# A change to a kernel

A Trainium2 kernel in Tile for eight cores. Each change is traced through the code before it is run; then its result is given, and at the end why.

## The inputs

From the reference program:

~~~python
kernel_name = 'mk_cond_seq_d2_seqx_r4_7568c9'
~~~

The reference program's inputs, by name, type and shape, before any split over the cores:

~~~text
x: bfloat16 [128, 64, 256]
cond_1024: bfloat16 [128, 256]
L0_cond_mat_qkv_w: bfloat16 [768, 256]
L0_cond_q_bias: bfloat16 [256]
L0_cond_v_bias: bfloat16 [256]
L0_cond_scale_mul: bfloat16 [1, 16, 1, 1]
L0_cond_proj_w: bfloat16 [256, 256]
L0_cond_proj_b: bfloat16 [256]
L0_cond_ada_w: bfloat16 [1536, 256]
L0_cond_ada_b: bfloat16 [1536]
L0_cond_fc1_w: bfloat16 [1024, 256]
L0_cond_fc1_b: bfloat16 [1024]
L0_cond_fc2_w: bfloat16 [256, 1024]
L0_cond_fc2_b: bfloat16 [256]
L1_cond_norm_g: bfloat16 [256]
L1_cond_norm_b: bfloat16 [256]
L1_cond_Wq: bfloat16 [256, 256]
L1_cond_bq: bfloat16 [256]
L1_cond_Wk: bfloat16 [256, 256]
L1_cond_bk: bfloat16 [256]
L1_cond_Wv: bfloat16 [256, 256]
L1_cond_bv: bfloat16 [256]
L1_cond_emb_W: bfloat16 [256, 512]
L1_cond_emb_b: bfloat16 [512]
L1_cond_sn_g: bfloat16 [256]
L1_cond_sn_b: bfloat16 [256]
L1_cond_out_W: bfloat16 [256, 256]
L1_cond_out_b: bfloat16 [256]
~~~

## The kernel

This version passes the check below.

~~~python
import math
from contextlib import ExitStack, nullcontext
import concourse.bass as bass
import concourse.tile as tile
from concourse import mybir
from concourse.libnrt import PhysicalAddress, get_dma_mask_from_physical, logical_to_physical_core_id
BF = mybir.dt.bfloat16
F32 = mybir.dt.float32
AF = mybir.ActivationFunctionType
OP = mybir.AluOpType
AX = mybir.AxisListType
ET = mybir.EngineType
NT = 8
NCH = 4
LAG = 2
TPC = 2
CT = 256
def input_shard_spec():
    ax = ("core_a", "core_b", "hbm")
    return {"x": (ax, None, None), "cond_1024": (ax, None)}
def kernel(tc, ins, outs):
    nc = tc.nc
    out = outs[0]
    V, S, G, PE = nc.vector, nc.scalar, nc.gpsimd, nc.tensor
    groups = [list(range(8))]
    with ExitStack() as es:
        cst = es.enter_context(tc.tile_pool(name="cst", bufs=1))
        wk = es.enter_context(tc.tile_pool(name="wk", bufs=3))
        ps_a = es.enter_context(tc.tile_pool(name="ps_a", bufs=3, space=bass.MemoryType.PSUM))
        ps_y = es.enter_context(tc.tile_pool(name="ps_y", bufs=4, space=bass.MemoryType.PSUM))
        ps_b = es.enter_context(tc.tile_pool(name="ps_b", bufs=1, space=bass.MemoryType.PSUM))
        dr = es.enter_context(tc.tile_pool(name="dr", bufs=1, space=bass.MemoryType.DRAM))
        def C(shape, dt, name):
            return cst.tile(shape, dt, name=name)
        def W(shape, dt, name, tag=None, bufs=None):
            return wk.tile(shape, dt, name=name, tag=tag or name, **({"bufs": bufs} if bufs else {}))
        def PA(shape, dt, name):
            return ps_a.tile(shape, dt, name=name, tag="A")
        def PY(shape, dt, name):
            return ps_y.tile(shape, dt, name=name, tag="Y")
        def PB(shape, dt, name):
            return ps_b.tile(shape, dt, name=name, tag="B")
        S.preload_act_table_set("natural_log_exp_and_others")
        startup = tc.manual_schedule(engines={ET.PE, ET.DVE, ET.Activation, ET.Pool})
        startup.__enter__()
        ident = C([128, 128], BF, "ident")
        G.memset(ident[:], 0.0)
        G.affine_select(out=ident[:], in_=ident[:], compare_op=OP.not_equal, fill=1.0, base=0,
                        pattern=[[-1, 128]], channel_multiplier=1)
        nhalf = C([128, NT], F32, "nhalf")
        G.memset(nhalf[:], -0.5)
        ones = C([128, 256], BF, "ones")
        V.memset(ones[:], 0.0)
        V.memset(ones[0:1, :], 1.0)
        x_sb = C([128, NT, 256], BF, "x_sb")
        xv = ins["x"][:, :, :].rearrange("s l c -> (s l) c").rearrange("(t p) c -> p t c", p=128)
        cond_sb = C([16, 256], BF, "cond_sb")
        adaT = C([128, 2, 1536], BF, "adaT")
        qkvT = C([128, 2, 768], BF, "qkvT")
        projT = C([128, 2, 256], BF, "projT")
        fc1T = C([128, 2, 1024], BF, "fc1T")
        fc2T = C([128, 8, 256], BF, "fc2T")
        ada_w = ins["L0_cond_ada_w"]
        def row(name, n, eng):
            t = C([1, n], BF, "r_" + name)
            eng.dma_start(out=t[:], in_=ins[name][:].unsqueeze(0))
            return t
        nc.scalar.dma_start(out=cond_sb[:], in_=ins["cond_1024"][:, :])
        nc.sync.dma_start(out=x_sb[:, 0:2], in_=xv[:, 0:2])
        nc.sync.dma_start_transpose(out=adaT[:, :, 512:1280], in_=ada_w[512:1280, :])
        nc.sync.dma_start_transpose(out=qkvT[:], in_=ins["L0_cond_mat_qkv_w"][:, :])
        adab = row("L0_cond_ada_b", 1536, nc.scalar)
        qb = row("L0_cond_q_bias", 256, nc.scalar)
        smr = C([1, 16], BF, "smr")
        nc.scalar.dma_start(out=smr[:], in_=ins["L0_cond_scale_mul"][:, :, :, :].rearrange("a h b c -> a (h b c)"))
        nc.sync.dma_start(out=x_sb[:, 2:8], in_=xv[:, 2:8])
        nc.sync.dma_start_transpose(out=adaT[:, :, 0:512], in_=ada_w[0:512, :])
        vbias = row("L0_cond_v_bias", 256, nc.scalar)
        projb = row("L0_cond_proj_b", 256, nc.scalar)
        nc.sync.dma_start_transpose(out=projT[:], in_=ins["L0_cond_proj_w"][:, :])
        nc.sync.dma_start_transpose(out=adaT[:, :, 1280:1536], in_=ada_w[1280:1536, :])
        fc1b = row("L0_cond_fc1_b", 1024, nc.sync)
        W1 = C([128, 2, 768], BF, "W1")
        for i, n in enumerate(("L1_cond_Wq", "L1_cond_Wk", "L1_cond_Wv")):
            nc.sync.dma_start(out=W1[:, :, 256 * i:256 * i + 256], in_=ins[n][:, :].rearrange("(k p) o -> p k o", p=128))
        vb_col = C([4, 256], BF, "vb_col")
        for i, n in enumerate(("L1_cond_norm_g", "L1_cond_norm_b", "L1_cond_sn_g", "L1_cond_sn_b")):
            nc.sync.dma_start(out=vb_col[i:i + 1, :], in_=ins[n][:].unsqueeze(0))
        bq = row("L1_cond_bq", 256, nc.sync)
        bv = row("L1_cond_bv", 256, nc.sync)
        nc.sync.dma_start_transpose(out=fc1T[:], in_=ins["L0_cond_fc1_w"][:, :])
        nc.sync.dma_start_transpose(out=fc2T[:], in_=ins["L0_cond_fc2_w"][:, :])
        embW = C([128, 2, 512], BF, "embW")
        nc.sync.dma_start(out=embW[:], in_=ins["L1_cond_emb_W"][:, :].rearrange("(k p) o -> p k o", p=128))
        embb = row("L1_cond_emb_b", 512, nc.sync)
        outW = C([128, 2, 256], BF, "outW")
        nc.sync.dma_start(out=outW[:], in_=ins["L1_cond_out_W"][:, :].rearrange("(k p) o -> p k o", p=128))
        wz = C([128, 512], BF, "wz")
        V.memset(wz[:], 0.0)
        gblk = C([128, 8], BF, "gblk")
        V.tensor_reduce(out=gblk[:], in_=ident[:].rearrange("p (a b) -> p a b", b=16), axis=AX.X, op=OP.max)
        onehot = C([128, 4, 64], BF, "onehot")
        V.tensor_copy(onehot[:], ident[:, :4].unsqueeze(2).to_broadcast([128, 4, 64]))
        gsum = C([128, 32], BF, "gsum")
        G.memset(gsum[:], 0.0)
        G.tensor_copy(gsum[:, 0:8], gblk[:])
        e16 = C([1, 128], BF, "e16")
        G.memset(e16[:], 0.0)
        selg = C([128, 4, 8], BF, "selg")
        G.tensor_copy(selg[:], ident[:].rearrange("p (j a) -> p j a", a=32)[:, :, 0:8])
        expd = C([128, 4, 128], BF, "expd")
        G.tensor_copy(expd[:].rearrange("p j (a b) -> p j a b", b=16),
                      selg[:].unsqueeze(3).to_broadcast([128, 4, 8, 16]))
        def layer_norm(src, eps, act=False):
            st = W([128, TPC, 6], F32, "st")
            mv = W([128, TPC, 2], F32, "mv")
            for t in range(TPC):
                V.bn_stats(st[:, t], src[:, t])
            for t in range(TPC):
                V.bn_aggr(mv[:, t], st[:, t])
            rs = W([128, TPC], F32, "rs")
            ve = W([128, TPC], F32, "ve")
            V.tensor_scalar(ve[:], mv[:, :, 1], eps, None, OP.add)
            G.tensor_tensor(rs[:], ve[:], nhalf[:, :TPC], OP.pow)
            xh = W([128, TPC, 256], BF, "xh")
            if act:
                nb = W([128, TPC], F32, "nb")
                V.scalar_tensor_tensor(nb[:], mv[:, :, 0], -1.0, rs[:], OP.mult, OP.mult)
                for t in range(TPC):
                    S.activation(xh[:, t], src[:, t], AF.Identity, scale=rs[:, t:t + 1], bias=nb[:, t:t + 1])
                return xh
            for t in range(TPC):
                V.tensor_scalar(xh[:, t], src[:, t], mv[:, t, 0:1], rs[:, t:t + 1], OP.subtract, OP.mult)
            return xh
        w = PB([128, 512], F32, "warm")
        for _ in range(8):
            PE.matmul(w[:], lhsT=ident[:], rhs=wz[:], start=True, stop=True)
        ctp = PA([128, 2, 16], BF, "ctp")
        for k in range(2):
            PE.transpose(ctp[:, k], cond_sb[:, 128 * k:128 * k + 128], ident[:16, :16])
        ex = C([128, 32], F32, "ex")
        S.activation(ex[:], ctp[:].rearrange("p a b -> p (a b)"), AF.Exp, scale=-1.0)
        xh0 = layer_norm(x_sb[:, 0:2], 1e-6)
        V.tensor_scalar(ex[:], ex[:], 1.0, None, OP.add)
        V.reciprocal(ex[:], ex[:])
        scT = C([128, 2, 16], BF, "scT")
        V.tensor_tensor(scT[:].rearrange("p a b -> p (a b)"), ex[:], ctp[:].rearrange("p a b -> p (a b)"), OP.mult)
        smp = PB([128, 1], F32, "smp")
        for j in range(2):
            G.tensor_copy(e16[:, 32 * j:32 * j + 8], smr[:, 8 * j:8 * j + 8])
        PE.matmul(smp[:], lhsT=e16[:], rhs=ones[0:1, 0:1], start=True, stop=True)
        lsc = C([128, 1], F32, "lsc")
        V.tensor_scalar(lsc[:], smp[:], float(math.log(100.0)), 10.0 * math.log(2.0), OP.min, OP.add)
        def ada_pair(i):
            adp = PB([128, 4, 16], F32, "adp")
            for blk in range(4):
                col = (512, 1024)[blk // 2] + 256 * i + 128 * (blk % 2)
                for k in range(2):
                    PE.matmul(adp[:, blk], lhsT=adaT[:, k, col:col + 128], rhs=scT[:, k], start=(k == 0), stop=False)
                PE.matmul(adp[:, blk], lhsT=adab[:, col:col + 128], rhs=ones[0:1, :16], start=False, stop=True)
            sc = C([128, 2, 16], BF, f"sc{i}")
            V.tensor_scalar(sc[:], adp[:, 0:2], 1.0, None, OP.add)
            sh = C([128, 2, 16], BF, f"sh{i}")
            V.tensor_copy(sh[:], adp[:, 2:4])
            return sc, sh
        state0 = {}
        def dense(*specs):
            ts = [cst.tile([128, 2, 16, 64], BF, name=name, tag=tag) for _, name, tag in specs]
            for t, (_, name, _) in zip(ts, specs):
                P_[name] = t[:].rearrange("p k s l -> p k (s l)")
            def fill(c):
                for t, (src, _, _) in zip(ts, specs):
                    state0["dense"] = G.tensor_copy(t[:, :, 4 * c:4 * c + 4], src[:, :, 4 * c:4 * c + 4].unsqueeze(3).to_broadcast([128, 2, 4, 64]))
            return fill
        sc1, sh1 = ada_pair(0)
        P_ = {"sc1": sc1, "sh1": sh1}
        P_["f1"] = dense((sc1[:], "S1", "D0"), (sh1[:], "H1", "D2"))
        P_["f1"](0)
        def columns(rowt, n, name, dt=F32):
            p = PB([128, n], F32, "colp")
            for k in range(n):
                PE.matmul(p[:, k:k + 1], lhsT=rowt[:, 128 * k:128 * k + 128], rhs=ones[0:1, 0:1], start=True, stop=True)
            t = C([128, n], dt, name)
            state0["columns"] = V.tensor_copy(t[:], p[:])
            return t
        qbc = columns(qb, 2, "qbc")
        start_end = state0["columns"]
        pool_end = state0["dense"]
        startup.__exit__(None, None, None)
        brow = C([128, 5, 256], BF, "brow")
        V.memset(brow[:], 0.0)
        def gammas():
            gmp = PB([16, 512], F32, "gmp")
            for k in range(2):
                PE.matmul(gmp[:], lhsT=scT[:, k], rhs=adaT[:, k, 0:512], start=(k == 0), stop=False)
            PE.matmul(gmp[:], lhsT=ones[0:1, :16], rhs=adab[:, 0:512], start=False, stop=True)
            gms = C([16, 512], BF, "gms")
            S.activation(gms[:], gmp[:], AF.Copy)
            gmd = dr.tile([16, 512], BF, name="gmd")
            nc.sync.dma_start(out=gmd[:], in_=gms[:])
            Gam = C([128, NT, 512], BF, "Gam")
            gv = gmd[:].rearrange("(t two) c -> two t c", two=2)
            for h in range(2):
                nc.sync.dma_start(out=Gam[64 * h:64 * h + 64], in_=gv[h:h + 1].broadcast_to([64, NT, 512]))
            return Gam
        def transposed(xh):
            tp = PA([128, 2, 256], BF, "tp")
            for t in range(TPC):
                for k in range(2):
                    PE.transpose(tp[:, k, 128 * t:128 * t + 128], xh[:, t, 128 * k:128 * k + 128], ident[:])
            return tp
        def tok(c):
            return slice(CT * c, CT * c + CT)
        x1 = C([128, NT, 256], BF, "x1")
        x2 = C([128, NT, 256], BF, "x2")
        y_out = x1
        state = {"last_exp0": None, "last_gelu": None, "exps": 0, "gelus": 0}
        def after_gelu():
            return tc.issue_after(state["last_gelu"].ins) if state["last_gelu"] is not None else nullcontext()
        Vas = []
        for i in range(NCH):
            va = C([128, TPC, 16, 17], BF, f"va{i}")
            G.memset(va[:, :, :, 16:17], 1.0)
            Vas.append(va)
        def attn(c, safe):
            cs = slice(2 * c, 2 * c + 2)
            if c == 0 and not safe:
                xh = xh0
            else:
                with (nullcontext() if safe else tc.issue_after(start_end.ins)):
                    xh = layer_norm(x_sb[:, cs], 1e-6)
                    if c:
                        P_["f1"](c)
            yield
            tp = transposed(xh)
            xm = W([128, 2, CT], BF, "xm")
            V.tensor_tensor(xm[:], tp[:], P_["S1"][:, :, tok(c)], OP.mult)
            V.tensor_tensor(xm[:], xm[:], P_["H1"][:, :, tok(c)], OP.add)
            yield
            raw = W([128, 2, 2, CT], BF, "raw", bufs=3)
            sq = W([128, 2, 2, CT], BF, "sq", bufs=2)
            for i in range(2):
                p = PA([128, 2, CT], F32, "qkp")
                for m in range(2):
                    col = 256 * i + 128 * m
                    for k in range(2):
                        PE.matmul(p[:, m], lhsT=qkvT[:, k, col:col + 128], rhs=xm[:, k], start=(k == 0), stop=(k == 1))
                if i == 0:
                    for m in range(2):
                        S.activation(raw[:, i, m], p[:, m], AF.Identity, bias=qbc[:, m:m + 1])
                        S.activation(sq[:, i, m], p[:, m], AF.Square, bias=qbc[:, m:m + 1])
                else:
                    S.activation(raw[:, i], p[:], AF.Copy)
                    S.activation(sq[:, i], p[:], AF.Square)
            vp = PA([128, TPC, 256], F32, "vp")
            for t in range(TPC):
                for k in range(2):
                    PE.matmul(vp[:, t], lhsT=xm[:, k, 128 * t:128 * t + 128], rhs=qkvT[:, k, 512:768], start=(k == 0), stop=(k == 1))
            va = Vas[c]
            S.activation(va[:, :, :, 0:16], vp[:].rearrange("p t (h d) -> p t h d", d=16), AF.Copy)
            yield
            ssp = PB([128, CT], F32, "ssp")
            for j in range(4):
                PE.matmul(ssp[32 * j:32 * j + 32], lhsT=gsum[:], rhs=sq[:, j // 2, j % 2], start=True, stop=True, tile_position=(0, 32 * j))
            ssm = W([128, CT], F32, "ssm")
            V.tensor_scalar(ssm[:], ssp[:], 1e-24, None, OP.max)
            S.activation(ssm[:], ssm[:], AF.Ln, scale=float(2 ** 20))
            rT = W([128, CT], BF, "rT")
            S.activation(rT[:], ssm[:], AF.Exp, scale=-0.5, bias=lsc[:])
            yield
            nrm = W([128, 2, 2, CT], BF, "nrm", bufs=3)
            for i in range(2):
                rp = PA([128, 2, CT], F32, "rp")
                for m in range(2):
                    state["rp"] = PE.matmul(rp[:, m], lhsT=expd[:, 2 * i + m], rhs=rT[:], start=True, stop=True)
                nrm_i = V.tensor_tensor(nrm[:, i], raw[:, i], rp[:], OP.mult)
            odd = W([128, 2, 2, CT], BF, "odd", bufs=3)
            state["odd"] = nc.sync.dma_start(out=odd[0:112], in_=nrm[16:128])
            if not safe and c == 0:
                with tc.issue_after(state["rp"].ins), tc.issue_after(nrm_i.ins):
                    l1_params()
                    P_["Gam"] = gammas()
                    proj_bias()
                    ffn_params()
            srcs = (nrm, odd)
            yield
            nm4 = None
            if safe:
                mxr = W([128, TPC, 4, 32], BF, "mxr", bufs=1)
                V.memset(mxr[:], 0.0)
                mx = W([128, 4, TPC, 4], BF, "mx", bufs=1)
                spq = [PY([128, 512], F32, "spq") for _ in range(4)]
                for par in range(2):
                    for m in range(2):
                        for t in range(TPC):
                            for s in range(2):
                                for g in range(4):
                                    o = (t * 4 + m * 2 + par) * 64
                                    a, b = 32 * g, 32 * g + 16
                                    tk = slice(128 * t + 64 * s, 128 * t + 64 * s + 64)
                                    PE.matmul(spq[g][64 * s:64 * s + 64, o:o + 64], lhsT=srcs[par][a:b, 0, m, tk],
                                              rhs=srcs[par][a:b, 1, m, tk], start=True, stop=True, tile_position=(a, 64 * s))
                for g in range(4):
                    V.tensor_reduce(out=mx[:, g], in_=spq[g][:].rearrange("p (t j k) -> p t j k", t=2, k=64),
                                    axis=AX.X, op=OP.max)
                for rg in range(4):
                    for t in range(TPC):
                        V.tensor_copy(mxr[:, t, rg, 0:16].rearrange("p (g j) -> p g j", j=4), mx[:, :, t])
                mtp = PA([128, CT], BF, "mtp")
                for t in range(TPC):
                    PE.transpose(mtp[:, 128 * t:128 * t + 128], mxr[:, t].rearrange("p a b -> p (a b)"), ident[:])
                nm4 = W([128, CT], BF, "nm4", bufs=1)
                V.tensor_scalar(nm4[:], mtp[:], -1.0, None, OP.mult)
            P = W([128, 4, TPC, 4, 64], BF, "P", tag="big", bufs=3)
            sp = [PY([128, 512], F32, "sp") for _ in range(4)]
            for par in range(2):
                for m in range(2):
                    for t in range(TPC):
                        for s in range(2):
                            for g in range(4):
                                j = m * 2 + par
                                o = (t * 4 + j) * 64
                                a, b = 32 * g, 32 * g + 16
                                tk = slice(128 * t + 64 * s, 128 * t + 64 * s + 64)
                                state["sp"] = PE.matmul(sp[g][64 * s:64 * s + 64, o:o + 64], lhsT=srcs[par][a:b, 1, m, tk], rhs=srcs[par][a:b, 0, m, tk],
                                          start=True, stop=not safe, tile_position=(a, 64 * s))
                                if safe:
                                    PE.matmul(sp[g][64 * s:64 * s + 64, o:o + 64], lhsT=P_["sel"][a:b, 4 * g + j], rhs=nm4[a:b, tk],
                                              start=False, stop=True, tile_position=(a, 64 * s))
            for g in range(4):
                e = S.activation(P[:, g].rearrange("p t j q -> p (t j q)"), sp[g][:], AF.Exp)
            state["last_exp0"] = e
            state["exps"] += 1
            yield
            rec = W([128, TPC, 16], F32, "rec")
            on = W([128, TPC, 16, 16], BF, "on")
            for t in range(TPC):
                o_ = PY([128, 16, 17], F32, "op")
                for h in range(16):
                    m, g, par = h // 8, (h % 8) // 2, h % 2
                    for s in range(2):
                        PE.matmul(o_[64 * s:64 * s + 64, h], lhsT=P[64 * s:64 * s + 64, g, t, m * 2 + par], rhs=va[64 * s:64 * s + 64, t, h],
                                  start=True, stop=True, tile_position=(64 * s, 64 * s))
                V.reciprocal(rec[:, t], o_[:, :, 16])
                V.tensor_tensor(on[:, t], o_[:, :, 0:16], rec[:, t].unsqueeze(2).to_broadcast([128, 16, 16]), OP.mult)
            yield
            tp2 = transposed(on[:].rearrange("p t h d -> p t (h d)"))
            oT = W([128, 2, CT], BF, "oT")
            S.activation(oT[:], tp2[:], AF.Copy)
            yield
            pp = PA([128, TPC, 256], F32, "pp")
            for t in range(TPC):
                for k in range(2):
                    PE.matmul(pp[:, t], lhsT=oT[:, k, 128 * t:128 * t + 128], rhs=projT[:, k], start=(k == 0), stop=False)
                PE.matmul(pp[:, t], lhsT=ones[:, :128], rhs=brow[:, 0], start=False, stop=True)
            tt = W([128, TPC, 256], BF, "tt")
            V.tensor_tensor(tt[:], pp[:], P_["Gam"][:, cs, 0:256], OP.mult)
            V.tensor_tensor(x1[:, cs], tt[:], x_sb[:, cs], OP.add)
            yield
        def proj_bias():
            vbc = columns(vbias, 2, "vbc", BF)
            pbp = PB([1, 256], F32, "pbp")
            for k in range(2):
                PE.matmul(pbp[:], lhsT=vbc[:, k:k + 1], rhs=projT[:, k], start=(k == 0), stop=False)
            PE.matmul(pbp[:], lhsT=ones[0:1, 0:1], rhs=projb[:], start=False, stop=True)
            V.tensor_copy(brow[0:1, 0], pbp[:])
        def ffn_params():
            nc.sync.dma_start(out=brow[0:1, 1], in_=ins["L0_cond_fc2_b"][:].unsqueeze(0))
            nc.sync.dma_start(out=brow[0:1, 4], in_=ins["L1_cond_out_b"][:].unsqueeze(0))
            sc2, sh2 = ada_pair(1)
            P_["f2"] = dense((sc2[:], "S2", "D1"), (sh2[:], "H2", "D3"))
            P_.update(sc2=sc2, sh2=sh2, f1c=columns(fc1b, 8, "f1c"))
        def ffn(c):
            cs = slice(2 * c, 2 * c + 2)
            xh = layer_norm(x1[:, cs], 1e-6)
            P_["f2"](c)
            yield
            tp = transposed(xh)
            xm = W([128, 2, CT], BF, "xm")
            V.tensor_tensor(xm[:], tp[:], P_["S2"][:, :, tok(c)], OP.mult)
            V.tensor_tensor(xm[:], xm[:], P_["H2"][:, :, tok(c)], OP.add)
            yield "exps"
            hT = W([128, 8, CT], BF, "hT", tag="big", bufs=3)
            for q in range(4):
                hp = PY([128, 2, CT], F32, "hp")
                for fi in range(2):
                    f = 2 * q + fi
                    for k in range(2):
                        PE.matmul(hp[:, fi], lhsT=fc1T[:, k, 128 * f:128 * f + 128], rhs=xm[:, k], start=(k == 0), stop=(k == 1))
                with (tc.issue_after(state["last_exp0"].ins) if state["last_exp0"] is not None else nullcontext()):
                    for fi in range(2):
                        f = 2 * q + fi
                        state["last_gelu"] = S.activation(hT[:, f], hp[:, fi], AF.Gelu, bias=P_["f1c"][:, f:f + 1])
                if q % 2:
                    yield
            state["gelus"] += 1
            fp = PA([128, TPC, 256], F32, "fp")
            for t in range(TPC):
                for f in range(8):
                    PE.matmul(fp[:, t], lhsT=hT[:, f, 128 * t:128 * t + 128], rhs=fc2T[:, f], start=(f == 0), stop=False)
                PE.matmul(fp[:, t], lhsT=ones[:, :128], rhs=brow[:, 1], start=False, stop=True)
            tt = W([128, TPC, 256], BF, "tt")
            V.tensor_tensor(tt[:], fp[:], P_["Gam"][:, cs, 256:512], OP.mult)
            V.tensor_tensor(x2[:, cs], tt[:], x1[:, cs], OP.add)
            yield
        def l1_params():
            quiet = tc.issue_after(pool_end.ins)
            quiet.__enter__()
            Gt = C([128, NT, 256], BF, "Gt")
            cv = ins["cond_1024"][:, :].rearrange("(t two) c -> two t c", two=2)
            for h in range(2):
                nc.sync.dma_start(out=Gt[64 * h:64 * h + 64], in_=cv[h:h + 1].broadcast_to([64, NT, 256]))
            vcp = PB([128, 2, 4], BF, "vcp")
            for k in range(2):
                PE.transpose(vcp[:, k], vb_col[:, 128 * k:128 * k + 128], ident[:4, :4])
            vc = C([128, 2, 4], F32, "vc")
            V.tensor_copy(vc[:], vcp[:])
            nb_bf = C([128, 2], BF, "nb_bf")
            V.tensor_copy(nb_bf[:], vcp[:, :, 1])
            W1g = C([128, 2, 768], BF, "W1g")
            for k in range(2):
                G.tensor_tensor(W1g[:, k], W1[:, k], vc[:, k, 0:1].to_broadcast([128, 768]), OP.mult)
            hsum = C([128, 2, 16], F32, "hsum")
            wqv = W1g[:, :, 0:256].rearrange("p k (h d) -> p k h d", d=16)
            V.tensor_reduce(out=hsum[:], in_=wqv, axis=AX.X, op=OP.add)
            V.tensor_scalar(hsum[:], hsum[:], 1.0 / 16, None, OP.mult)
            for k in range(2):
                V.tensor_tensor(wqv[:, k], wqv[:, k], hsum[:, k].unsqueeze(2).to_broadcast([128, 16, 16]), OP.subtract)
            outWh = C([128, 2, 256], BF, "outWh")
            G.tensor_scalar(outWh[:], outW[:], 0.5, None, OP.mult)
            qbf = C([1, 256], F32, "qbf")
            for i, (col, br) in enumerate(((0, bq), (512, bv))):
                p = PB([1, 256], F32, "qvp")
                for k in range(2):
                    PE.matmul(p[:], lhsT=nb_bf[:, k:k + 1], rhs=W1[:, k, col:col + 256], start=(k == 0), stop=False)
                PE.matmul(p[:], lhsT=ones[0:1, 0:1], rhs=br[:], start=False, stop=True)
                if i == 0:
                    bsum = C([1, 16], F32, "bsum")
                    pv = p[:].rearrange("p (h d) -> p h d", d=16)
                    V.tensor_reduce(out=bsum[:], in_=pv, axis=AX.X, op=OP.add)
                    V.tensor_scalar(bsum[:], bsum[:], 1.0 / 16, None, OP.mult)
                    V.tensor_tensor(qbf[:].rearrange("p (h d) -> p h d", d=16), pv, bsum[:].unsqueeze(2).to_broadcast([1, 16, 16]), OP.subtract)
                    G.tensor_copy(brow[0:1, 2], qbf[:])
                else:
                    V.tensor_copy(brow[0:1, 3], p[:])
            emp = PB([128, 4, 16], F32, "emp")
            for blk in range(4):
                for k in range(2):
                    PE.matmul(emp[:, blk], lhsT=embW[:, k, 128 * blk:128 * blk + 128], rhs=scT[:, k], start=(k == 0), stop=False)
                PE.matmul(emp[:, blk], lhsT=embb[:, 128 * blk:128 * blk + 128], rhs=ones[0:1, :16], start=False, stop=True)
            em1 = C([128, 2, 16], F32, "em1")
            V.tensor_scalar(em1[:], emp[:, 0:2], 1.0, None, OP.add)
            Ac = C([128, 2, 16], BF, "Ac")
            Bc = C([128, 2, 16], BF, "Bc")
            for k in range(2):
                V.tensor_scalar(Ac[:, k], em1[:, k], vc[:, k, 2:3], None, OP.mult)
                V.scalar_tensor_tensor(Bc[:, k], em1[:, k], vc[:, k, 3:4], emp[:, 2 + k], OP.mult, OP.add)
            qc0 = columns(brow[0:1, 2], 2, "qc0")
            qshift = C([128, 2], F32, "qshift")
            G.tensor_scalar(qshift[:], qc0[:], -40.0, None, OP.add)
            noh = C([128, 4, 64], BF, "noh")
            G.tensor_scalar(noh[:], onehot[:, 0:4], -1.0, None, OP.mult)
            mkrs = []
            for i in range(3):
                t = C([128, 256], BF, f"mkr{i}")
                G.memset(t[:], 0.0)
                mkrs.append(t)
            nohv = noh[:].rearrange("p a b -> p (a b)")
            g2 = C([128, 2], BF, "g2")
            V.tensor_reduce(out=g2[:], in_=gblk[:].rearrange("p (g a) -> p a g", a=2), axis=AX.X, op=OP.max)
            v1s, ctxs = [], []
            for i in range(3):
                t = C([128, 2, 4, 34], BF, f"ctx{i}")
                G.tensor_copy(t[:, :, :, 32:34].rearrange("p s j a -> p (s j) a"), g2[:].unsqueeze(1).to_broadcast([128, 8, 2]))
                ctxs.append(t)
                t = C([128, TPC, 8, 33], BF, f"v1_{i}")
                G.memset(t[:, :, :, 32:33], 1.0)
                v1s.append(t)
            state["late"] = G.tensor_copy(W([128, 8], BF, "latet")[:], gblk[:])
            quiet.__exit__(None, None, None)
            P_.update(W1g=W1g, outWh=outWh, Gt=Gt, mkrs=mkrs, v1s=v1s, ctxs=ctxs, nohv=nohv, g2=g2, qshift=qshift, qc0=qc0, Ac=Ac, Bc=Bc, qbf=qbf)
        def safety_flag():
            onec = C([128, 1], BF, "onec")
            G.memset(onec[:], 1.0)
            wsq = W([128, 2, 256], BF, "wsq", tag="u")
            G.tensor_tensor(wsq[:], P_["W1g"][:, :, 0:256], P_["W1g"][:, :, 0:256], OP.mult)
            n2p = PB([1, 256], F32, "n2p")
            for k in range(2):
                PE.matmul(n2p[:], lhsT=onec[:], rhs=wsq[:, k], start=(k == 0), stop=(k == 1))
            bad = W([1, 256], F32, "bad", tag="th")
            V.tensor_scalar(bad[:], n2p[:], (110.0 / 16.0) ** 2, None, OP.is_gt)
            G.tensor_tensor(P_["qbf"][:], P_["qbf"][:], P_["qbf"][:], OP.mult)
            V.scalar_tensor_tensor(bad[:], P_["qbf"][:], 100.0, bad[:], OP.is_gt, OP.max)
            V.scalar_tensor_tensor(bad[:, 0:16], smr[:], math.log(80.0), bad[:, 0:16], OP.is_gt, OP.max)
            badr = C([1, 1], F32, "badr")
            V.tensor_reduce(out=badr[:], in_=bad[:], axis=AX.X, op=OP.max)
            flag = C([1, 1], mybir.dt.int32, "flag")
            V.tensor_copy(flag[:], badr[:])
            P_["flag"] = flag
        def open_collective():
            land = C([128, 7, NT, 256], BF, "land")
            land2 = dr.tile([128, 7, NT, 256], BF, name="land2")
            cc = es.enter_context(tc.collective(replica_groups=groups, shared_outs=[land[:], land2[:]], sems=NCH + 1))
            tc.add_manual_dep(cc.barrier_signals[0], state["late"].ins.name,
                              mybir.DependencyInfo(mybir.DependencyClass.NoSync, mybir.DependencyReason.DATA), reason="after the attention")
            P_.update(land=land, land2=land2, cc=cc)
        def layer1(c, safe):
            W1g, outWh, Gt, mkrs, v1s, ctxs, nohv, g2, qshift = (P_[k] for k in ("W1g", "outWh", "Gt", "mkrs", "v1s", "ctxs", "nohv", "g2", "qshift"))
            cs = slice(2 * c, 2 * c + 2)
            xh = layer_norm(x2[:, cs], 1e-5, True)
            if c == 0:
                P_["f3"] = dense((P_["Ac"][:], "Ad", "D0"), (P_["Bc"][:], "Bd", "D1"))
            yield
            tp = transposed(xh)
            xn = W([128, 2, CT], BF, "xn", tag="xm")
            S.activation(xn[:], tp[:], AF.Copy)
            yield
            ktp = PA([128, 2, CT], F32, "ktp")
            for m in range(2):
                for k in range(2):
                    PE.matmul(ktp[:, m], lhsT=W1g[:, k, 256 + 128 * m:384 + 128 * m], rhs=xn[:, k], start=(k == 0), stop=(k == 1))
            mk = W([128, 2, 4], BF, "mk")
            V.tensor_reduce(out=mk[:], in_=ktp[:].rearrange("p m (s l) -> p m s l", l=64), axis=AX.X, op=OP.max)
            mkp = PB([4, 256], BF, "mkp")
            for m in range(2):
                PE.transpose(mkp[:, 128 * m:128 * m + 128], mk[:, m], ident[:])
            mkr = mkrs[c % 3]
            V.tensor_copy(mkr[0:4], mkp[:])
            yield "gelus"
            kp = PA([128, TPC, 256], F32, "kp")
            for t in range(TPC):
                for k in range(2):
                    PE.matmul(kp[:, t], lhsT=xn[:, k, 128 * t:128 * t + 128], rhs=W1g[:, k, 256:512], start=(k == 0), stop=False)
                PE.matmul(kp[:, t], lhsT=nohv[:, 128 * t:128 * t + 128], rhs=mkr[:], start=False, stop=True)
            Ek = W([128, TPC, 256], BF, "Ek")
            with after_gelu():
                S.activation(Ek[:], kp[:], AF.Exp)
            vp = PA([128, TPC, 256], F32, "v1p")
            for t in range(TPC):
                for k in range(2):
                    PE.matmul(vp[:, t], lhsT=xn[:, k, 128 * t:128 * t + 128], rhs=W1g[:, k, 512:768], start=(k == 0), stop=False)
                PE.matmul(vp[:, t], lhsT=ones[:, :128], rhs=brow[:, 3], start=False, stop=True)
            v1 = v1s[c % 3]
            S.activation(v1[:, :, :, 0:32], vp[:].rearrange("p t (g d) -> p t g d", d=32), AF.Copy)
            yield
            nmq = None
            if safe:
                qn = PA([128, TPC, 256], F32, "qn")
                for t in range(TPC):
                    for k in range(2):
                        PE.matmul(qn[:, t], lhsT=xn[:, k, 128 * t:128 * t + 128], rhs=W1g[:, k, 0:256], start=(k == 0), stop=False)
                    PE.matmul(qn[:, t], lhsT=ones[:, :128], rhs=brow[:, 2], start=False, stop=True)
                mq = W([128, TPC, 16], BF, "mq", bufs=1)
                V.tensor_reduce(out=mq[:], in_=qn[:].rearrange("p t (h d) -> p t h d", d=16), axis=AX.X, op=OP.max)
                mqp = PA([16, CT], BF, "mqp")
                for t in range(TPC):
                    PE.transpose(mqp[:, 128 * t:128 * t + 128], mq[:, t], ident[:])
                nmq = W([16, CT], BF, "nmq", bufs=1)
                V.tensor_scalar(nmq[:], mqp[:], -1.0, None, OP.mult)
            qp = PA([128, 2, CT], F32, "q1p")
            for m in range(2):
                for k in range(2):
                    PE.matmul(qp[:, m], lhsT=W1g[:, k, 128 * m:128 * m + 128], rhs=xn[:, k], start=(k == 0), stop=(k == 1 and not safe))
                if safe:
                    PE.matmul(qp[:, m], lhsT=P_["exph"][:, m], rhs=nmq[:], start=False, stop=True)
            Eq = W([128, 2, CT], BF, "Eq", tag="oT")
            with after_gelu():
                for m in range(2):
                    S.activation(Eq[:, m], qp[:, m], AF.Exp, bias=(P_["qc0"] if safe else qshift)[:, m:m + 1])
            yield
            cp = [PY([128, 4, 64], F32, "cp") for _ in range(2)]
            for t in range(TPC):
                for m in range(2):
                    for s in range(2):
                        for g in range(4):
                            PE.matmul(cp[s][32 * g:32 * g + 32, 2 * t + m, 0:33],
                                      lhsT=Ek[64 * s:64 * s + 64, t, 128 * m + 32 * g:128 * m + 32 * g + 32],
                                      rhs=v1[64 * s:64 * s + 64, t, 4 * m + g], start=True, stop=True, tile_position=(64 * s, 32 * g))
            rd = W([128, 2, 4], F32, "rd")
            mr = W([128, 8, 2], BF, "mr")
            for s in range(2):
                V.reciprocal(rd[:, s], cp[s][:, :, 32])
            V.tensor_tensor(mr[:], g2[:].unsqueeze(1).to_broadcast([128, 8, 2]),
                            rd[:].rearrange("p s j -> p (s j)").unsqueeze(2).to_broadcast([128, 8, 2]), OP.mult)
            ctx = ctxs[c % 3]
            for s in range(2):
                V.tensor_tensor(ctx[:, s, :, 0:32].rearrange("p j (a l) -> p j a l", l=16),
                                cp[s][:, :, 0:32].rearrange("p j (a l) -> p j a l", l=16),
                                mr[:, 4 * s:4 * s + 4].unsqueeze(3).to_broadcast([128, 4, 2, 16]), OP.mult)
            yield
            yn = W([128, TPC, 2, 4, 32], BF, "yn", tag="on")
            rq = W([128, 4, 4, 2], F32, "rq")
            yp = [PY([128, 4, 64], F32, "yp") for _ in range(4)]
            for t in range(TPC):
                for m in range(2):
                    for s in range(2):
                        for g in range(4):
                            PE.matmul(yp[g][64 * s:64 * s + 64, 2 * t + m, 0:34],
                                      lhsT=Eq[32 * g:32 * g + 32, m, 128 * t + 64 * s:128 * t + 64 * s + 64],
                                      rhs=ctx[32 * g:32 * g + 32, s, 2 * t + m], start=True, stop=True, tile_position=(32 * g, 64 * s))
            for g in range(4):
                V.reciprocal(rq[:, g], yp[g][:, :, 32:34])
                V.tensor_tensor(yn[:, :, :, g].rearrange("p t m (a l) -> p (t m) a l", l=16),
                                yp[g][:, :, 0:32].rearrange("p j (a l) -> p j a l", l=16),
                                rq[:, g].unsqueeze(3).to_broadcast([128, 4, 2, 16]), OP.mult)
            yield
            P_["f3"](c)
            yh = layer_norm(yn[:].rearrange("p t m g l -> p t (m g l)"), 1e-5, True)
            yield
            tp3 = transposed(yh)
            hm = W([128, 2, CT], BF, "hm")
            V.tensor_tensor(hm[:], tp3[:], P_["Ad"][:, :, tok(c)], OP.mult)
            G.tensor_tensor(hm[:], hm[:], P_["Bd"][:, :, tok(c)], OP.add)
            th = W([128, 2, CT], BF, "th")
            with after_gelu():
                S.activation(th[:], hm[:], AF.Tanh, scale=0.5)
            yield
            u = W([128, 2, CT], BF, "u")
            V.tensor_tensor(u[:], hm[:], th[:], OP.mult)
            yield
            fp = PA([128, TPC, 256], F32, "fop")
            for t in range(TPC):
                ts_ = slice(128 * t, 128 * t + 128)
                for k in range(2):
                    PE.matmul(fp[:, t], lhsT=hm[:, k, ts_], rhs=outWh[:, k], start=(k == 0), stop=False)
                for k in range(2):
                    PE.matmul(fp[:, t], lhsT=u[:, k, ts_], rhs=outWh[:, k], start=False, stop=False)
                PE.matmul(fp[:, t], lhsT=ones[:, :128], rhs=brow[:, 4], start=False, stop=True)
            tt = W([128, TPC, 256], BF, "tt")
            V.tensor_tensor(tt[:], fp[:], Gt[:, cs], OP.mult)
            (G if c < NCH - 1 else V).tensor_tensor(y_out[:, cs], tt[:], x2[:, cs], OP.add)
        entered = []
        def ship(cs, dst_tile, sem):
            cc = P_["cc"]
            for arm in tc.SwitchCoreId([ET.Pool], n=128):
                r = arm.logical % 8
                if r == 0:
                    if not entered:
                        cc.wait_entry_barrier(synchronizes=[])
                    continue
                dst = logical_to_physical_core_id(arm.logical - r, arm.node_id_4)
                pa = PhysicalAddress.from_phys(dst, node_id=arm.node_id_4)
                cc.remote_dma(dst_tile[:, r - 1, cs], y_out[:, cs], remote_sem=sem, pid=pa.pnc, routing_id=pa.rid,
                              dma_engine_mask=get_dma_mask_from_physical(arm.pa.phys, dst))
            entered.append(1)
        ov = out[:, :, :].rearrange("s l c -> (s l) c").rearrange("(r t p) c -> p r t c", r=8, p=128)
        def store(cs, src_tile, sem):
            cc = P_["cc"]
            for arm in tc.SwitchCoreId([ET.Pool, ET.SP], n=128):
                if arm.logical % 8 == 0:
                    nsend = sum(bin(get_dma_mask_from_physical(logical_to_physical_core_id(arm.logical + r, arm.node_id_4), arm.pa.phys)).count("1") for r in range(1, 8))
                    cc.wait_inc(sem, nsend, acquire=[src_tile[:, :, cs]])
                    nc.sync.dma_start(out=ov[:, 0, cs], in_=y_out[:, cs])
                    for r in range(7):
                        nc.sync.dma_start(out=ov[:, r + 1, cs], in_=src_tile[:, r, cs])
        def cslice(c):
            return slice(2 * c, 2 * c + 2)
        def chunk(c, safe, deliver):
            yield from attn(c, safe)
            yield from ffn(c)
            if not safe and c == NCH - 1:
                safety_flag()
            yield from layer1(c, safe)
            if deliver:
                if c == 0:
                    open_collective()
                cc = P_["cc"]
                ship(cslice(c), P_["land"], cc.sems[c])
                yield
                if c:
                    store(cslice(c - 1), P_["land"], cc.sems[c - 1])
        def wavefront(gens, lag):
            n = len(gens)
            prog, need, done = [0] * n, [None] * n, [False] * n
            while not all(done):
                for c in range(n):
                    if done[c] or (c and not done[c - 1] and prog[c - 1] - prog[c] < lag):
                        continue
                    if need[c] is not None and state[need[c]] < n:
                        continue
                    try:
                        need[c] = next(gens[c])
                        prog[c] += 1
                    except StopIteration:
                        done[c] = True
        with tc.manual_schedule(engines={ET.PE, ET.DVE, ET.Activation}):
            wavefront([chunk(c, False, True) for c in range(NCH)], LAG)
        land, land2, cc, flag, sc1, sc2, sh1 = (P_[k] for k in ("land", "land2", "cc", "flag", "sc1", "sc2", "sh1"))
        store(cslice(NCH - 1), land, cc.sems[NCH - 1])
        unsafe = nc.values_load(flag[0:1, 0:1], min_val=0, max_val=1)
        state.update(last_exp0=None, last_gelu=None, exps=0, gelus=0)
        with tc.If(unsafe != 0):
            sel = W([128, 16, 64], BF, "sel", tag="sq", bufs=2)
            selr = C([128, 32], F32, "selr")
            V.tensor_reduce(out=selr[:], in_=ident[:].rearrange("p (g r) -> p r g", r=32), axis=AX.X, op=OP.max)
            V.tensor_copy(sel[:], selr[:, 0:16].unsqueeze(2).to_broadcast([128, 16, 64]))
            P_["sel"] = sel
            exph = W([16, 2, 128], BF, "exph", tag="hm")
            V.tensor_copy(exph[:].rearrange("p m (a b) -> p m a b", b=16),
                          ident[0:16, 0:16].rearrange("p (m a) -> p m a", a=8).unsqueeze(3).to_broadcast([16, 2, 8, 16]))
            eh = C([16, 2, 128], BF, "eh")
            V.tensor_copy(eh[:], exph[:])
            P_["exph"] = eh
            P_["f1"] = dense((sc1[:], "S1", "D0"), (sh1[:], "H1", "D2"))
            P_["f1"](0)
            P_["f2"] = dense((sc2[:], "S2", "D1"), (P_["sh2"][:], "H2", "D3"))
            for step in (lambda c: attn(c, True), ffn):
                for c in range(NCH):
                    for _ in step(c):
                        pass
            for c in range(NCH):
                for _ in layer1(c, True):
                    pass
            ship(slice(0, NT), land2, cc.sems[NCH])
            store(slice(0, NT), land2, cc.sems[NCH])
~~~

## The check

Each version is built for the chip and then run in the instruction-level simulator with its race detector on. The run must end, and the outputs must be finite and agree with the reference within bounds. A version can fail by a data race, a semaphore race, a deadlock, NaN or inf, wrong values, a read of memory that it has not written, or a refusal by the build. The simulator fills memory that was never written with NaN and refuses most reads of bytes that still belong to an earlier tile. Tile gives a tile its slot at its first write; tiles of one tag take their slots in the order in which the code first writes them, while other ready work may be reordered; a deadlock over slots is found when the kernel is built.

## Change 1, to the kernel above

~~~diff
--- before.py
+++ after.py
@@ -12,7 +12,7 @@
 ET = mybir.EngineType
 NT = 8
 NCH = 4
-LAG = 2
+LAG = 3
 TPC = 2
 CT = 256
 def input_shard_spec():
@@ -672,12 +672,15 @@
         def wavefront(gens, lag):
             n = len(gens)
             prog, need, done = [0] * n, [None] * n, [False] * n
+            moved = True
             while not all(done):
+                free, moved = not moved, False
                 for c in range(n):
-                    if done[c] or (c and not done[c - 1] and prog[c - 1] - prog[c] < lag):
+                    if done[c] or (c and not free and not done[c - 1] and prog[c - 1] - prog[c] < lag):
                         continue
                     if need[c] is not None and state[need[c]] < n:
                         continue
+                    moved = True
                     try:
                         need[c] = next(gens[c])
                         prog[c] += 1
~~~

### Trace

1. Hunks.
 - Hunk 1 sets `LAG = 3`. It touches only the `wavefront` call, hence the code order of all chunk steps on PE, DVE and Activation.
 - Hunk 2 adds `moved` and `free`. A pass that follows one in which nothing moved ignores the lag but still honours `need`. No operand, shape, tile, bank or semaphore line changes.

2. Steps of `chunk`, numbered by the yield that ends each: attn 1-9 (exps counted in 6), ffn 10-14 ("exps" at 11, gelus counted in 14), layer1 15-24 ("gelus" at 17), the ship at 25.

3. Can the Python loop hang? At first c0..c3 gain one step per pass, two apart: pass 3 gives 3,1; pass 7 gives 7,5,3,1; pass 11 gives 11,9,7,5. Now c0 needs `state["exps"]` of 4 and has 3. Pass 12: the differences are 2 < 3, so nothing moves. Pass 13 is free: c1→10, c2→8, c3→6, and exps is 4. Pass 14: c0→12. Pass 15: 13,11,9,7. Pass 19: 17,15,13,11, with gelus 2.

4. Second stall. Pass 20 moves nothing. Free pass 21: c1 16, c2 14, c3 12. Pass 22 nothing. Free 23: c1 17, c2 15, c3 13. Pass 24 nothing. Free 25: c2 16, c3 14, and gelus is 4. Passes 26-28: c0 18, 19, 20, with c1 18 in pass 28. Pass 29: 21,19,17,15; pass 33: 25,23,21,19. Then `done` lifts the lag. The loop ends, and no chunk overtakes its predecessor.

5. The three engines keep code order, so a tile whose first write precedes the last reader of every holder of its tag's slots could deadlock. Tag "xm" (3 slots) is the longest-lived: attn xm 2-3, ffn xm 11-13, xn 16-19 (`qp` reads it in 19).
 - Pass 17: c1's ffn xm ends, c2's starts. Pass 18: c0's xn. Pass 19: c2's xm ends in step 13, then c3's xm starts.
 - Pass 21: c1's xn is written with c0's xn and c3's xm live: three in all.
 - Pass 23: c3's step 13 ends its xm. Pass 25: c2's xn makes three again (c0, c1, c2).
 - Pass 27: c0's step 19 ends its xn. Pass 29: c1's ends. Pass 30: c3's xn joins c2's only.
 The count never reaches four.

6. Is the order of release a trouble? At pass 25 the freed slot is c3's xm, younger than c0's live xn. A strict rotation would block Activation on c0's step 19, which comes later. Slots come from a free pool and are taken at the first write, so any released slot serves. The printed code imposes no rotation.

7. Other tags across yields.
 - "big": c3's P from pass 13 to 15, c0's hT 14-16, c1's 16-18, c2's 18-21, c3's 21-25: at most two live.
 - "oT": c2's 13-15, c3's 16-17; Eq of c0 27-29, c1 29-31. Fits.
 - "sq" with 2 slots: steps 3-4, while chunks start two passes apart. nrm/odd: c3's written in pass 11, read in 13, with c2's already read in 10. xh: at most three. Ek: c0 26-28, then c1. hm, u, th, on: one or two.
 - PSUM tags A, Y and B hold nothing over a yield; `sp`, `yp` and `cp` are consumed in their own steps.

8. Dense tags, one slot each. `P_["f3"] = dense(...)` runs in c0 step 15, pass 17, before c3's `P_["f2"](c)` in pass 18 and its S2 read in pass 19. Does Bd (D1) take S2's slot too early? Bd is first written by `P_["f3"](c)` in c0 step 22, pass 30, after every read of S2; the tile() call takes no slot. Ad (D0) follows the last S1 read, c3 step 2 in pass 8.

9. Shared statics. `mkrs[c % 3]`: c3 writes index 0 in pass 31, c0 read it in pass 26. `v1s`: c3 writes in pass 32, c0 read in pass 28. `ctxs`: c3 writes in pass 34, c0 read in pass 29. `y_out` aliases x1, but each chunk overwrites only its own slice, after its step 14 read.

10. Ordering edges. ffn step 12 takes `last_exp0` only after exps is 4; `after_gelu()` is used from step 18, after gelus is 4. Both point backwards in code, so no cycle forms. Ships still come 0, 1, store 0, 2, store 1, 3, store 2, with `cc.sems[c]` per chunk, so the counts stand. `safety_flag` in c3 step 15 (pass 29) finds W1g and qbf long written.

11. Weighing: the arithmetic is unchanged and no fault was found. The riskiest access is c2's xn in pass 25, with all three "xm" slots in use; c3's `hp` matmuls in step 13, pass 23, free the one it needs. A pass is expected, the remaining doubt being a slot deadlock.

Verdict before the run: it passes the check (chance of passing: 82 in 100).

### Result

The version passed the check.

## Why change 1 passed

A near version deadlocked:

~~~text
concourse.bass_interp.DeadlockException: Deadlock detected!
Tile sq_391 (needed by I-398, InstActivation from kernel.py::251) is waiting for a slot of tag 'sq' (without tag= or offset=, a tile's tag is its name) of pool 'wk' (bufs=2); all of that tag's slots are held by sq_343, sq_367.
Tile qkp_416 (needed by I-417, InstMatmult from kernel.py::247) is waiting for a slot of tag 'A' of pool 'ps_a' (bufs=3); all of that tag's slots are held by qkp_392, qkp_401, vp_408.
If the tiles on a line above must be live at the same time, raise bufs= for their tag or give some of them another tag.
[cut]
~~~

From that version to this one:

~~~diff
--- before.py
+++ after.py
@@ -13,5 +13,5 @@
 NT = 8
 NCH = 4
-LAG = 1
+LAG = 3
 TPC = 2
 CT = 256
~~~

The easiest place to break is tag "sq", with `bufs=2`. Each chunk writes `sq` in attn's third step and reads it in the fourth, in the `ssp` matmuls. `tc.manual_schedule` keeps PE and Activation in code order, so the order from `wavefront` decides how many are live.

`LAG = 3` is what holds here. After pass 3 the counts are 3,1,0,0 and after pass 5 they are 5,3,1,0, so each chunk reads its `sq` one pass before the next chunk writes one.

With `LAG = 1`, c0 moves first and each later chunk then has its difference of 1, so all four run step 3 in one pass. Likely `sq_343` and `sq_367` are c0's and c1's, and c2's `sq_391` holds up Activation at I-398. Likely `qkp_392`, `qkp_401` and `vp_408` are c2's, undrained behind it, so c3's `qkp_416` holds up PE. The `ssp` matmuls that would free `sq_343` come later on PE. The message states the slot rule; the code sets the order.

The wider lag needs `free`: at 11,9,7,5 c0 lacks `exps` of 4 and every difference is 2, so without it the Python loop would not end (not run). No free pass comes before every `sq` has been read.

On a chip. No chip run of this version is shown, and a pass in the simulator leaves that open.

The trace in hindsight. Steps 3, 4, 5 and 7 decided it. On recounting, the stalls are at 11,9,7,5 and 17,15,13,11, with free passes 13, 21, 23 and 25; tag "xm" peaks at three of its three slots, in passes 21 and 25. Step 7 closed the tag that the near version deadlocked on: `sq` lives over steps 3-4, and chunks start two passes apart. Step 6 rested on slots being handed out from a free pool, not in strict rotation. The clean build settles that no slot cycle arises in this order, which was the doubt left in step 11.

To carry over. When a change alters how generators interleave under manual schedules, run the scheduling loop by hand, stalls included. Count for each tag the tiles written but not yet read for the last time against its `bufs`, because a lag that puts every chunk's third step in one pass overfills two slots.
